# A change to a kernel

A Trainium2 kernel in Tile. Each change is traced through the code before it is run; then its result is given, and at the end why.

## The inputs

From the reference program:

~~~python
kernel_name = 'mk_gnn_preln_d2_gnn_r16_0e59d2'
~~~

The reference program's inputs, by name, type and shape:

~~~text
x: float32 [3125, 256]
src: int32 [103125]
dst: int32 [103125]
edge_type_8: int32 [103125]
L0_gnn_W0: float32 [8, 256, 256]
L0_gnn_b0: float32 [256]
L0_gnn_W1: float32 [8, 256, 256]
L0_gnn_b1: float32 [256]
L1_gnn_W_nb: float32 [256, 256]
L1_gnn_b_nb: float32 [256]
L1_gnn_W_self: float32 [256, 256]
L1_gnn_b_self: float32 [256]
~~~

## The kernel

This version passes the check below. Parts that the changes do not touch are left out, as marked.

~~~python
import math
from contextlib import ExitStack
import concourse.bass as bass
import concourse.tile as tile
from concourse import mybir
from concourse._compat import with_exitstack
F32 = mybir.dt.float32
FR = mybir.dt.float32r
BF = mybir.dt.bfloat16
I32 = mybir.dt.int32
I16 = mybir.dt.int16
AF = mybir.ActivationFunctionType
OP = mybir.AluOpType
AX = mybir.AxisListType
PSUM = bass.MemoryType.PSUM
DRAM = bass.MemoryType.DRAM
N = 3125
D = 256
R = 8
E = 103125
NT = 25
NP = NT * 128
NJ = 806
EP = NJ * 128
GN = 8
NG = (N + 1 + GN - 1) // GN
GC = 3
CAP = GC * 128
GW = NT * GN
EPS = 1e-5
ABOVE = 40.0
BELOW = 75.0
# ... lines 33 to 38 stand in the diff
    return 5.0 * math.sqrt(1e5 * max(q * (1.0 - q), 0.0)) / 33.0 + 4.0
def _chunk_range(j):
    e0, e1 = 128 * j, 128 * j + 127
    lo = e0 / 33.0 - _slack(e0 / E)
    hi = e1 / 33.0 + _slack(min(e1 / E, 1.0))
    return max(int(math.floor(lo)), 0), min(int(math.ceil(hi)), N)
def _windows():
    ws = []
    j = 0
    while j < NJ:
        lo = _chunk_range(j)[0]
        lo = min(lo, NP - 128)
        k = j
        cap = 128 if j < NJ - 64 else 12 if j < NJ - 36 else 6
        while k < min(NJ, j + cap) and _chunk_range(k)[1] <= lo + 127:
            k += 1
        hi = _chunk_range(k - 1)[1]
        ws.append((lo, hi, j, k))
        j = k
    return ws
WINDOWS = _windows()
def _start_range(g):
    c = 33.0 * GN * g
    q = min(c / E, 1.0)
    s = 5.0 * math.sqrt(1e5 * q * (1.0 - q)) + 64.0
    return max(int((c - s) // 128), 0), min(int((c + s) // 128) + 1, NJ)
@with_exitstack
def gnn_kernel(ctx: ExitStack, tc, x, src_c, dst_c, et_c, src_r, dst_r, base, W0, b0, W1, b1,
               WnT, bn, WsT, bs, out):
    nc = tc.nc
    cst = ctx.enter_context(tc.tile_pool(name="cst", bufs=1))
    dr = ctx.enter_context(tc.tile_pool(name="dr", bufs=1, space=DRAM))
    tab0 = dr.tile([N, R * D], F32, name="tab0")
    tab1 = dr.tile([N, R * D], F32, name="tab1")
    pairs = dr.tile([EP, 2], F32, name="pairs")
    adj = dr.tile([NT, 128, NT * 128], F32, name="adj")
# ... lines 75 to 82 stand in the diff
                   allow_small_or_imprecise_dtypes=True)
    dif = cst.tile([128, 384], F32, name="dif")
    nc.gpsimd.iota(dif, pattern=[[1, 384]], base=-128, channel_multiplier=-1,
                   allow_small_or_imprecise_dtypes=True)
    shf = cst.tile([128, 384], F32, name="shf")
    nc.vector.tensor_scalar(shf, dif, 0.0, None, op0=OP.is_equal)
    ident = shf[:, 128:256]
    eps = cst.tile([128, 1], F32, name="eps")
    nc.gpsimd.memset(eps, EPS)
    shift = cst.tile([128, 1], F32, name="shift")
    nc.gpsimd.memset(shift, SHIFT)
    ones = cst.tile([128, 128], F32, name="ones")
    nc.gpsimd.memset(ones, 1.0)
    idx = cst.tile([128, NJ], I32, name="idx")
    dcf = cst.tile([128, NJ], F32, name="dcf")
    dwf = cst.tile([128, NJ], F32, name="dwf")
    bad = cst.tile([1, 1], F32, name="bad")
    fi = cst.tile([1, 1], I32, name="fi")
    fi2 = cst.tile([1, 1], I32, name="fi2")
    nc.vector.memset(fi2, 0)
    def bcast(ap, n):
        return bass.AP(tensor=ap.tensor, offset=ap.offset, ap=[[0, 128], [1, n]])
    bt0 = cst.tile([128, 2, D], F32, name="bt0")
    bt1 = cst.tile([128, 2, D], F32, name="bt1")
    bsn = cst.tile([128, 2, D], F32, name="bsn")
    def split(pool, src, shape, tag):
        hi = pool.tile(shape, FR, name=tag + "h", tag=tag + "h")
        lo = pool.tile(shape, FR, name=tag + "l", tag=tag + "l")
# ... lines 111 to 129 stand in the diff
        mv = pool.tile([128, 2], F32, name="mv")
        nc.vector.bn_aggr(mv, st)
        rs = pool.tile([128, 1], F32, name="rs")
        nc.scalar.activation(rs, mv[:, 1:2], AF.Sqrt, bias=eps)
        nc.vector.reciprocal(rs, rs)
        nm = pool.tile([128, 1], F32, name="nm")
        nc.vector.tensor_scalar(nm, mv[:, 0:1], rs, -1.0, op0=OP.mult, op1=OP.mult)
        nc.scalar.activation(h, xt, AF.Relu, bias=nm, scale=rs)
    def weights(pool, W, eng, later=None):
        hi = pool.tile([128, 2, R * D], FR, name="Wh", tag="Wh")
        lo = pool.tile([128, 2, R * D], FR, name="Wl", tag="Wl")
        for q in range(4):
            raw = pool.tile([128, 2, 512], F32, name="raw", tag="raw", bufs=4)
            for k in range(2):
                eng.dma_start(raw[:, k, :].rearrange("p (r o) -> p r o", r=2),
                              W[2 * q:2 * q + 2, 128 * k:128 * k + 128, :].rearrange("r i o -> i r o"))
            def part(raw=raw, c=slice(512 * q, 512 * q + 512)):
                for k in range(2):
                    nc.scalar.copy(hi[:, k, c], raw[:, k, :])
                    nc.vector.tensor_tensor(lo[:, k, c], raw[:, k, :], hi[:, k, c], op=OP.subtract)
            if later is None:
                part()
            else:
                later.append(part)
        return hi, lo
    def weights_sn(pool):
        hi = pool.tile([128, 2, 2 * D], FR, name="Sh", tag="Sh")
        lo = pool.tile([128, 2, 2 * D], FR, name="Sl", tag="Sl")
# ... lines 158 to 160 left out
        rw = raw.rearrange("p k a o -> p k (a o)")
        nc.scalar.copy(hi, rw)
        nc.vector.tensor_tensor(lo, rw, hi, op=OP.subtract)
        return hi, lo
    def relation_rows(wk, rw, p_tp, p_T, h, W, bt, tab, t):
        hT = transposed(wk, p_tp, h)
        row = rw.tile([128, R * D], F32, name="row", tag="row")
        for q in range(R // 2):
            ps = p_T.tile([128, 512], F32, name="psT", tag="psT")
            products(ps, hT, W, 512 * q, 512 * q + 512)
            pre = rw.tile([128, 512], F32, name="pre", tag="pre")
            nc.vector.tensor_tensor(pre, ps, bt.rearrange("p k o -> p (k o)"), op=OP.add)
            nc.scalar.activation(row[:, 512 * q:512 * q + 512], pre, AF.Relu)
            if t == NT - 1:
                p = N - 128 * t
                nc.sync.dma_start(tab[128 * t:N, 512 * q:512 * q + 512], row[:p, 512 * q:512 * q + 512])
        if t < NT - 1:
            nc.sync.dma_start(tab[128 * t:128 * t + 128, :], row)
    def finish(wk, sm, p_tp, p_T, Wsn, t, agg):
        rows = slice(128 * t, 128 * t + 128)
        xt = wk.tile([128, D], F32, name="xt", tag="xt")
        nc.sync.dma_start(xt, x[rows, :])
        x1 = wk.tile([128, D], F32, name="x1", tag="x1")
        nc.vector.tensor_tensor(x1, agg, xt, op=OP.add)
        nc.sync.dma_start(x1d[rows, :], x1)
        h = wk.tile([128, D], F32, name="h", tag="h")
        layernorm_relu(sm, x1, h)
        nc.sync.dma_start(hd[rows, :], h)
        hT = transposed(wk, p_tp, h)
        ps = p_T.tile([128, 512], F32, name="psT", tag="psT")
        products(ps, hT, Wsn, 0, 512)
        sn = wk.tile([128, 2, D], F32, name="sn", tag="sn")
        nc.vector.tensor_tensor(sn, ps.rearrange("p (k o) -> p k o", k=2), bsn, op=OP.add)
        nc.sync.dma_start(sd[rows, :], sn[:, 0, :])
        nc.sync.dma_start(nbd[rows, :], sn[:, 1, :])
        return x1, h, sn[:, 0, :], sn[:, 1, :]
    starts = cst.tile([1, NG], I32, name="starts")
    with ExitStack() as es:
        w0 = es.enter_context(tc.tile_pool(name="w0", bufs=1))
        wk = es.enter_context(tc.tile_pool(name="wk0", bufs=3))
        sm = es.enter_context(tc.tile_pool(name="sm0", bufs=6))
        pp = es.enter_context(tc.tile_pool(name="prep", bufs=1))
        p_tp = es.enter_context(tc.tile_pool(name="p_tp0", bufs=2, space=PSUM))
        p_T = es.enter_context(tc.tile_pool(name="p_T0", bufs=4, space=PSUM))
        p_f = es.enter_context(tc.tile_pool(name="p_f", bufs=1, space=PSUM))
        def load_x(t):
            xt = wk.tile([128, D], F32, name="xt", tag="xt")
            nc.sync.dma_start(xt, x[128 * t:128 * t + 128, :])
            return xt
        def normalized(t):
            h = wk.tile([128, D], F32, name="h", tag="h")
            layernorm_relu(sm, load_x(t), h)
            return h
        ahead = [normalized(0)]
        W0s = weights(w0, W0, nc.sync)
# ... lines 216 to 218 left out
        for nm in ("d", "s", "e", "dr", "sr"):
            ints[nm] = pp.tile([128, NJ], I32, name="i" + nm)
        stb = pp.tile([1, NG], F32, name="stb")
        def load_edges():
            for nm, srcd in (("d", dst_c), ("s", src_c), ("e", et_c), ("dr", dst_r), ("sr", src_r)):
                nc.gpsimd.dma_start(ints[nm], srcd)
            nc.gpsimd.dma_start(stb, base)
            for bt, lb in ((bt1, (b1, b1)), (bsn, (bs, bn))):
                for k in range(2):
                    nc.gpsimd.dma_start(bt[:, k, :], bcast(lb[k], D))
        def window_offsets():
            nc.vector.tensor_copy(dcf, ints["d"])
            for lo, hi, j0, j1 in WINDOWS:
                nc.vector.tensor_scalar(dwf[:, j0:j1], dcf[:, j0:j1], float(lo), None, op0=OP.subtract)
        def gather_rows():
            nc.vector.scalar_tensor_tensor(idx, ints["s"], 8.0, ints["e"], op0=OP.mult, op1=OP.add)
        def window_test():
            mm = pp.tile([128, 2], F32, name="mm")
            nc.vector.tensor_reduce(mm[:, 0:1], dwf, AX.X, OP.max)
            nc.vector.tensor_reduce(mm[:, 1:2], dwf, AX.X, OP.min)
            nc.vector.tensor_scalar(mm[:, 1:2], mm[:, 1:2], -1.0, 127.0, op0=OP.mult, op1=OP.add)
            mx = pp.tile([128, 1], F32, name="mx")
            nc.vector.tensor_reduce(mx, mm, AX.X, OP.max)
            pm = p_f.tile([1, 128], F32, name="pm", tag="pf")
            nc.tensor.transpose(pm, mx, ident)
            fl = pp.tile([1, 1], F32, name="fl")
            nc.vector.tensor_reduce(fl, pm, AX.X, OP.max)
            nc.vector.tensor_scalar(fi, fl, 127.0, None, op0=OP.is_le)
        def edge_pairs():
            a2, c2 = ints["sr"], ints["dr"]
            pr = pp.tile([128, NJ, 2], F32, name="pr")
            t1 = pp.tile([128, NJ], F32, name="t1")
            t2 = pp.tile([128, NJ], F32, name="t2")
            def quotient(q, v, n):
                nc.vector.tensor_scalar(q, v, 1.0 / n, (n - 1) / (2.0 * n), op0=OP.mult, op1=OP.subtract)
                nc.vector.tensor_scalar(q, q, ROUND, ROUND, op0=OP.add, op1=OP.subtract)
            quotient(t1, a2, 128)
            nc.vector.scalar_tensor_tensor(pr[:, :, 1], t1, -128.0, a2, op0=OP.mult, op1=OP.add)
            quotient(t2, c2, GN)
            nc.vector.scalar_tensor_tensor(t2, t2, float(GW - GN), c2, op0=OP.mult, op1=OP.add)
            nc.vector.scalar_tensor_tensor(pr[:, :, 0], t1, float(GN), t2, op0=OP.mult, op1=OP.add)
            nc.sync.dma_start(pairs.rearrange("(p j) k -> p (j k)", p=128), pr.rearrange("p j k -> p (j k)"))
        cnt = pp.tile([128, NG], F32, name="cnt")
        scr = pp.tile([128, NJ], F32, name="scr")
        def group_counts(g0, g1):
            for g in range(g0, min(g1, NG)):
                j0, j1 = _start_range(g)
                nc.vector.tensor_scalar(scr[:, j0:j1], dcf[:, j0:j1], float(GN * g), None, op0=OP.is_lt,
                                        op1=OP.add, accum_out=cnt[:, g:g + 1])
        def group_starts():
            pc = p_f.tile([1, NG], F32, name="pc", tag="pf")
            nc.tensor.matmul(pc, ones[:, 0:1], cnt, start=True, stop=True)
            nc.vector.tensor_tensor(stb, stb, pc, op=OP.add)
            nc.vector.tensor_scalar(starts, stb, float(EP - CAP), 0.0, op0=OP.min, op1=OP.max)
        steps = {0: load_edges, 3: window_offsets, 4: window_test, 5: gather_rows, 6: edge_pairs, 20: group_starts}
        per_tile = -(-NG // 10)
        for i in range(10):
            steps[8 + i] = lambda i=i: group_counts(i * per_tile, (i + 1) * per_tile)
        for t in range(NT):
            h = ahead.pop(0) if ahead else normalized(t)
            relation_rows(wk, wk, p_tp, p_T, h, W0s, bt0, tab0, t)
            if t in steps:
# ... lines 281 to 295 stand in the diff
            p_w = lay.enter_context(tc.tile_pool(name="p_w", bufs=2, space=PSUM))
            p_c = lay.enter_context(tc.tile_pool(name="p_c", bufs=1, space=PSUM))
# ... lines 298 to 348 stand in the diff
                        g = state["f"]
                        state["f"] = g + 1
                        pg = ag.tile([128, GC, 2], F32, name="pg", tag="pg", bufs=8)
                        st = nc.sync.value_load(starts[0:1, g:g + 1], min_val=0, max_val=EP - CAP)
# ... lines 353 to 400 stand in the diff
            smax = big.tile([128, D], F32, name="smax")
# ... lines 402 to 478 stand in the diff
            r1 = ek.tile([128, 2], F32, name="r1", tag="r1")
            nc.vector.tensor_reduce(r1[:, 0:1], v, AX.XY, OP.max)
            nc.vector.tensor_reduce(r1[:, 1:2], acnt, AX.X, OP.add)
            pr1 = p_tp.tile([1, 2, 128], F32, name="pr1", tag="tp")
            nc.tensor.transpose(pr1[:, 0, :], r1[:, 0:1], ident)
            nc.tensor.transpose(pr1[:, 1, :], r1[:, 1:2], ident)
            f = ek.tile([1, 2], F32, name="f", tag="f")
            nc.vector.tensor_reduce(f[:, 0:1], pr1[:, 0, :], AX.X, OP.max)
            nc.vector.tensor_reduce(f[:, 1:2], pr1[:, 1, :], AX.X, OP.add)
# ... lines 488 to 513 stand in the diff
            ga = es.enter_context(tc.tile_pool(name="ga", bufs=1))
            sm = es.enter_context(tc.tile_pool(name="smg", bufs=4))
            p_g = es.enter_context(tc.tile_pool(name="p_g", bufs=2, space=PSUM))
            p_tp = es.enter_context(tc.tile_pool(name="p_tpg", bufs=1, space=PSUM))
            p_T = es.enter_context(tc.tile_pool(name="p_Tg", bufs=2, space=PSUM))
            W1s = weights(ga, W1, nc.scalar)
            Wsn = weights_sn(ga)
            def aggregate_any(tab):
                tv = tab.rearrange("n (r o) -> (n r) o", o=D)
                acc = ga.tile([128, NT, D], F32, name="accg", tag="accg")
                nc.vector.memset(acc, 0.0)
                with tc.For_i(0, NJ, 1) as j:
                    ix = gl.tile([128, 1], I32, name="ix", tag="ix")
                    nc.vector.tensor_copy(ix, idx[:, bass.ds(j, 1)])
                    dd = gl.tile([128, 1], F32, name="dd", tag="dd")
                    nc.vector.tensor_copy(dd, dcf[:, bass.ds(j, 1)])
# ... lines 530 to 533 left out
                    for t in range(NT):
                        dt_ = gl.tile([128, 1], F32, name="dt_", tag="dt_")
                        nc.vector.tensor_scalar(dt_, dd, float(128 * t), None, op0=OP.subtract)
                        oh = gl.tile([128, 128], F32, name="ohg", tag="ohg")
                        nc.vector.tensor_scalar(oh, iota, dt_, None, op0=OP.is_equal)
                        ps = p_g.tile([128, D], F32, name="psg", tag="psg")
                        nc.tensor.matmul(ps, oh, g, start=True, stop=True)
                        nc.vector.tensor_tensor(acc[:, t, :], acc[:, t, :], ps, op=OP.add)
                return acc
            acc = aggregate_any(tab0)
            for t in range(NT):
                relation_rows(gl, gl, p_tp, p_T, acc[:, t, :], W1s, bt1, tab1, t)
            acc = aggregate_any(tab1)
            for t in range(NT):
                finish(gl, sm, p_tp, p_T, Wsn, t, acc[:, t, :])
    fv2 = nc.values_load(fi2[0:1, 0:1], min_val=0, max_val=1)
    with tc.If(fv2 < 1):
        with ExitStack() as es:
            g1 = es.enter_context(tc.tile_pool(name="g1", bufs=1))
            g2 = es.enter_context(tc.tile_pool(name="g2", bufs=2))
            p_g = es.enter_context(tc.tile_pool(name="p_g1", bufs=4, space=PSUM))
            iots = g1.tile([128, NP], F32, name="iots")
            nc.gpsimd.iota(iots, pattern=[[1, NP]], base=0, channel_multiplier=0,
                           allow_small_or_imprecise_dtypes=True)
            scf = g1.tile([128, NJ], F32, name="scf")
            dgf = g1.tile([128, NJ], F32, name="dgf")
            for dst_f, src_d in ((scf, src_c), (dgf, dst_c)):
                raw = g1.tile([128, NJ], I32, name="rawi", tag="rawi")
                nc.sync.dma_start(raw, src_d)
                nc.vector.tensor_copy(dst_f, raw)
            A = g1.tile([128, NP], F32, name="A")
            nb = g1.tile([128, D], F32, name="nbg")
            mx = g1.tile([128, D], F32, name="mxg")
            den = g1.tile([128, D], F32, name="deng")
            num = g1.tile([128, D], F32, name="numg")
            RB = 25
            def rows(src_d, r, tag):
# ... lines 571 to 578 left out
            for t in range(NT):
                nc.vector.memset(A, 0.0)
                with tc.For_i(0, NJ, 1) as j:
# ... lines 582 to 584 left out
                    nc.vector.tensor_scalar(dc, dgf[:, bass.ds(j, 1)], float(128 * t), None, op0=OP.subtract)
                    od = g2.tile([128, 128], BF, name="od", tag="od")
                    nc.vector.tensor_scalar(od, iota, dc, None, op0=OP.is_equal)
                    os_ = g1.tile([128, NP], BF, name="os_", tag="os_")
                    nc.vector.tensor_scalar(os_, iots, sc, None, op0=OP.is_equal)
                    for c0 in range(0, NP, 512):
                        c1 = min(c0 + 512, NP)
                        ps = p_g.tile([128, 512], F32, name="psn", tag="psn")
# ... lines 593 to 625 left out
                x1 = g1.tile([128, D], F32, name="x1g", tag="x1g")
                nc.sync.dma_start(x1, x1d[128 * t:128 * t + 128, :])
                hh = g1.tile([128, D], F32, name="hhg", tag="hhg")
# ... lines 629 to 637 left out
def layout(x, src, dst, edge_type_8, L0_gnn_W0, L0_gnn_b0, L0_gnn_W1, L0_gnn_b1,
# ... lines 639 to 649 left out
    row = lambda v: v.reshape(128, NJ)
# ... lines 651 to 657 left out
def kernel(**inputs):
# ... lines 659 to 663 left out
    args = [nc.dram_tensor(f"in_{k}_dram", arrays[f"in_{k}_dram"].shape,
                           mybir.dt.from_np(arrays[f"in_{k}_dram"].dtype), kind="ExternalInput").ap()
            for k in _ORDER]
    args.append(nc.dram_tensor("out_0_dram", (NP, D), F32, kind="ExternalOutput").ap())
# ... lines 668 to 671 left out
~~~

## The check

Each version is built for the chip and then run in the instruction-level simulator with its race detector on. The run must end, and the outputs must be finite and agree with the reference within bounds. A version can fail by a data race, a semaphore race, a deadlock, NaN or inf, wrong values, a read of memory that it has not written, or a refusal by the build. The simulator fills memory that was never written with NaN and refuses most reads of bytes that still belong to an earlier tile. Tile gives a tile its slot at its first write; tiles of one tag take their slots in the order in which the code first writes them, while other ready work may be reordered; a deadlock over slots is found when the kernel is built.

## Change 1, to the kernel above

~~~diff
--- before.py
+++ after.py
@@ -33,6 +33,11 @@
 SHIFT = 10.0
 TINY = 1e-36
 ROUND = 12582912.0
+GB = 14
+OB = 10
+AHEAD = 5
+SLOT = 0.58
+TG = 3
 BLOCKS = [3, 3, 3, 3, 3, 3, 2, 2, 1, 2]
 BIG = 3.0e38
 def _slack(q):
@@ -75,8 +80,7 @@
     x1d = dr.tile([NP, D], F32, name="x1d")
     hd = dr.tile([NP, D], F32, name="hd")
     sd = dr.tile([NP, D], F32, name="sd")
-    xzd = dr.tile([NP, D], F32, name="xzd")
-    wd = dr.tile([NP, D], F32, name="wd")
+    xwd = dr.tile([NP, 2 * D], F32, name="xwd")
     nbd = dr.tile([NP, D], F32, name="nbd")
     iota = cst.tile([128, 128], F32, name="iota")
     nc.gpsimd.iota(iota, pattern=[[1, 128]], base=0, channel_multiplier=0,
@@ -111,19 +115,23 @@
         nc.scalar.copy(hi, src)
         nc.vector.tensor_tensor(lo, src, hi, op=OP.subtract)
         return hi, lo
-    def transposed(pool, psp, h):
+    def transposes(psp, h):
         pt = psp.tile([128, 2, 128], F32, name="pt", tag="tp")
         for k in range(2):
             nc.tensor.transpose(pt[:, k, :], h[:, 128 * k:128 * k + 128], ident)
-        return split(pool, pt, [128, 2, 128], "hT")
-    def products(ps, hT, W, c0, c1):
+        return pt
+    def transposed(pool, psp, h):
+        return split(pool, transposes(psp, h), [128, 2, 128], "hT")
+    def products_in(ps, hT, W, c0, c1):
         th, tl = hT
         wh, wl = W
-        ops = []
         for k in range(2):
-            ops += [(th, wh, k), (th, wl, k), (tl, wh, k)]
-        for i, (a, b, k) in enumerate(ops):
-            nc.tensor.matmul(ps, a[:, k, :], b[:, k, c0:c1], start=i == 0, stop=i == len(ops) - 1)
+            for i, (a, b) in enumerate(((th, wh), (th, wl), (tl, wh))):
+                nc.tensor.matmul(ps, a[:, k, :], b[:, k, c0:c1], start=k == 0 and i == 0, stop=k == 1 and i == 2)
+            yield 0.65
+    def products(ps, hT, W, c0, c1):
+        for _ in products_in(ps, hT, W, c0, c1):
+            pass
     def layernorm_relu(pool, xt, h):
         st = pool.tile([128, 6], F32, name="st")
         nc.vector.bn_stats(st, xt)
@@ -281,15 +289,18 @@
                 steps[t]()
     fv = nc.values_load(fi[0:1, 0:1], min_val=0, max_val=1)
     with tc.If(fv > 0) as cond:
-        fast = ExitStack()
-        with fast as fs:
+        with ExitStack() as fs:
+            fs.enter_context(tc.manual_schedule())
             per = fs.enter_context(tc.tile_pool(name="per", bufs=1))
             iotw = per.tile([128, GW], I16, name="iotw")
             nc.gpsimd.iota(iotw, pattern=[[1, GW]], base=0, channel_multiplier=0)
             acnt = per.tile([128, NG], F32, name="acnt")
             nodeg = per.tile([128, NT], F32, name="nodeg")
+            gbuf = [per.tile([128, D + 1], F32, name=f"g{i}") for i in range(GB)]
+            for g in gbuf:
+                nc.vector.memset(g[:, D:D + 1], 1.0)
             lay = fs.enter_context(ExitStack())
-            op_ = lay.enter_context(tc.tile_pool(name="oh", bufs=12))
+            op_ = lay.enter_context(tc.tile_pool(name="oh", bufs=OB))
             wv = lay.enter_context(tc.tile_pool(name="wv", bufs=10))
             wk = lay.enter_context(tc.tile_pool(name="wk", bufs=2))
             sm = lay.enter_context(tc.tile_pool(name="sm", bufs=4))
@@ -298,51 +309,78 @@
             p_tp = lay.enter_context(tc.tile_pool(name="p_tp", bufs=1, space=PSUM))
             p_T = lay.enter_context(tc.tile_pool(name="p_T", bufs=2, space=PSUM))
             p_a = lay.enter_context(tc.tile_pool(name="p_a", bufs=2, space=PSUM))
-            NB = 14
-            gbuf = []
-            for i in range(NB):
-                g = per.tile([128, D + 1], F32, name=f"g{i}")
-                nc.vector.memset(g[:, D:D + 1], 1.0)
-                gbuf.append(g)
-            def aggregate(tab, wid, done, tick):
+            urgent = []
+            later = []
+            clock = {"credit": 0.0}
+            def advance(queue):
+                for g in list(queue):
+                    try:
+                        clock["credit"] -= next(g)
+                    except StopIteration:
+                        queue.remove(g)
+            def tick():
+                clock["credit"] = min(clock["credit"] + SLOT, 2 * SLOT)
+                advance(urgent)
+                while later and clock["credit"] > 0:
+                    head = later[:1]
+                    advance(head)
+                    if not head:
+                        later.pop(0)
+            def drain(queue):
+                while queue:
+                    advance(queue)
+            def tile_sum(nxt, vals, wid):
+                use = [u for u in vals if WINDOWS[u][0] <= min(128 * nxt + 127, N) and WINDOWS[u][1] >= 128 * nxt]
+                pc = p_c.tile([128, D + 1], F32, name="pcm", tag="pcm")
+                for i, u in enumerate(use):
+                    d = WINDOWS[u][0] - 128 * nxt
+                    nc.tensor.matmul(pc[:, :wid], shf[:, 128 - d:256 - d], vals[u][:, :wid],
+                                     start=i == 0, stop=i == len(use) - 1)
+                return pc, 0.43 * len(use)
+            def aggregate(tab, wid, done, each):
                 tv = tab.rearrange("n (r o) -> (n r) o", o=D)
                 vals = {}
-                nxt = 0
+                last = [max(u for u, (l, h, _, _) in enumerate(WINDOWS) if l <= min(128 * t + 127, N) and h >= 128 * t)
+                        for t in range(NT)]
+                pws = {}
+                hot = {}
+                def one_hot(j):
+                    if j < NJ:
+                        hot[j] = op_.tile([128, 128], F32, name="oh", tag="oh")
+                        nc.vector.tensor_scalar(hot[j], iota, dwf[:, j:j + 1], None, op0=OP.is_equal)
+                def window(w, pw):
+                    yield 0
+                    vals[w] = wv.tile([128, D + 1], F32, name="wt", tag="wt")
+                    nc.scalar.copy(vals[w][:, :wid], pw[:, :wid])
+                    yield 0
+                    for t in range(NT):
+                        if last[t] == w:
+                            pc, c = tile_sum(t, vals, wid)
+                            yield c
+                            urgent.append(done(t, pc))
+                for j in range(AHEAD):
+                    one_hot(j)
                 for w, (lo, hi, j0, j1) in enumerate(WINDOWS):
                     pw = p_w.tile([128, D + 1], F32, name="pw", tag="pw")
                     for j in range(j0, j1):
-                        g = gbuf[j % NB]
+                        g = gbuf[j % GB]
                         nc.gpsimd.indirect_dma_start(
                             out=g[:, 0:D], out_offset=None, in_=tv,
                             in_offset=bass.IndirectOffsetOnAxis(ap=idx[:, j:j + 1], axis=0))
-                        oh = op_.tile([128, 128], F32, name="oh", tag="oh")
-                        nc.vector.tensor_scalar(oh, iota, dwf[:, j:j + 1], None, op0=OP.is_equal)
-                        nc.tensor.matmul(pw[:, :wid], oh, g[:, :wid], start=j == j0, stop=j == j1 - 1)
-                        tick(j)
-                    wt = wv.tile([128, D + 1], F32, name="wt", tag="wt")
-                    nc.scalar.copy(wt[:, :wid], pw[:, :wid])
-                    vals[w] = wt
-                    while nxt < NT:
-                        use = [u for u, (l, h, _, _) in enumerate(WINDOWS)
-                               if l <= min(128 * nxt + 127, N) and h >= 128 * nxt]
-                        if use[-1] > w:
-                            break
-                        pc = p_c.tile([128, D + 1], F32, name="pcm", tag="pcm")
-                        for i, u in enumerate(use):
-                            d = WINDOWS[u][0] - 128 * nxt
-                            nc.tensor.matmul(pc[:, :wid], shf[:, 128 - d:256 - d], vals[u][:, :wid],
-                                             start=i == 0, stop=i == len(use) - 1)
-                        done(nxt, pc)
-                        nxt += 1
+                        one_hot(j + AHEAD)
+                        nc.tensor.matmul(pw[:, :wid], hot.pop(j), g[:, :wid], start=j == j0, stop=j == j1 - 1)
+                        each(j)
+                        tick()
+                    urgent.append(window(w, pw))
+                drain(urgent)
             with ExitStack() as es:
                 w1 = es.enter_context(tc.tile_pool(name="w1", bufs=1))
                 rw = es.enter_context(tc.tile_pool(name="rw", bufs=2))
                 ab = es.enter_context(tc.tile_pool(name="ab", bufs=2))
-                ag = es.enter_context(tc.tile_pool(name="ag", bufs=4))
-                es.enter_context(tc.manual_schedule(engines={mybir.EngineType.SP}))
-                later = []
-                W1s = weights(w1, W1, nc.scalar, later)
-                state = {"g": 0, "f": 0, "at": None}
+                ag = es.enter_context(tc.tile_pool(name="ag", bufs=2 * GC))
+                parts = []
+                W1h, W1l = weights(w1, W1, nc.sync, parts)
+                state = {"f": 0, "at": {}}
                 fetched = {}
                 def fetch_pairs(n):
                     while state["f"] < min(n, NG):
@@ -353,48 +391,75 @@
                         nc.sync.dma_start(pg.rearrange("p c k -> p (c k)"),
                                           pairs[bass.ds(st, CAP), :].rearrange("(p c) k -> p (c k)", c=GC))
                         fetched[g] = pg
-                def adjacency_group():
-                    g = state["g"]
-                    state["g"] = g + 1
+                def adjacency_group(g):
                     t, q = divmod(g, 128 // GN)
                     if q == 0:
-                        state["at"] = ab.tile([128, NT, 128], FR, name="at", tag="at")
+                        at = ab.tile([128, NT, 128], FR, name="at", tag="at")
+                        state["at"][t] = at
                         if t == NT - 1:
-                            nc.vector.memset(state["at"].bitcast(F32), 0.0)
-                    at = state["at"]
-                    fetch_pairs(g + 6)
+                            c = GN * (NG - g)
+                            for u in range(NT):
+                                nc.gpsimd.memset(at[:, u, c:].bitcast(F32), 0.0)
+                    at = state["at"][t]
+                    fetch_pairs(g + 5)
                     pg = fetched.pop(g)
                     v = ag.tile([128, GC], F32, name="v", tag="v")
                     nc.vector.tensor_scalar(v, pg[:, :, 0], float(GW * g), None, op0=OP.subtract)
-                    ps = p_a.tile([128, GW], F32, name="psA", tag="psA")
+                    os_ = []
                     for c in range(GC):
                         ol = ag.tile([128, 128], BF, name="ol", tag="ol")
                         nc.vector.tensor_scalar(ol, iotw[:, 0:128], pg[:, c, 1:2], None, op0=OP.is_equal)
                         ov = ag.tile([128, GW], BF, name="ov", tag="ov")
                         nc.vector.tensor_scalar(ov, iotw, v[:, c:c + 1], None, op0=OP.is_equal)
+                        os_.append((ol, ov))
+                    yield 0
+                    ps = p_a.tile([128, GW], F32, name="psA", tag="psA")
+                    for c, (ol, ov) in enumerate(os_):
                         nc.tensor.matmul(ps, ol, ov, start=c == 0, stop=c == GC - 1)
+                    yield 0.27
                     nc.scalar.activation(at[:, :, GN * q:GN * q + GN], ps.rearrange("p (a b) -> p a b", b=GN),
                                          AF.Copy, accum_out=acnt[:, g:g + 1])
                     if q == 128 // GN - 1 or g == NG - 1:
                         for h in range(5):
+                            yield 0
                             nc.sync.dma_start(adj[t, :, 640 * h:640 * h + 640],
                                               at[:, 5 * h:5 * h + 5, :].rearrange("p a b -> p (a b)").bitcast(F32))
-                def tick_a(j):
-                    if later and j >= 12 and j % 6 == 0:
-                        later.pop(0)()
-                    while state["g"] < NG and state["g"] < NG * (j - 8) / (NJ - 60):
-                        adjacency_group()
+                def each_a(j):
+                    if parts and j >= 6 and j % 5 == 0:
+                        parts.pop(0)()
+                    while state["n"] < NG and state["n"] < NG * (j - 6) / (NJ - 40):
+                        urgent.append(adjacency_group(state["n"]))
+                        state["n"] += 1
+                state["n"] = 0
                 def after_a(t, pc):
                     h1 = wk.tile([128, D], F32, name="h", tag="h")
                     nc.scalar.copy(h1, pc[:, 0:D])
                     nc.vector.tensor_scalar(nodeg[:, t:t + 1], pc[:, D:D + 1], 0.0, None, op0=OP.is_equal)
-                    relation_rows(wk, rw, p_tp, p_T, h1, W1s, bt1, tab1, t)
-                aggregate(tab0, D + 1, after_a, tick_a)
-            fin = fs.enter_context(ExitStack())
-            big = fin.enter_context(tc.tile_pool(name="big", bufs=1))
-            tbl = fin.enter_context(tc.tile_pool(name="tbl", bufs=2))
-            ek = fin.enter_context(tc.tile_pool(name="ek", bufs=2))
-            aq = fin.enter_context(tc.tile_pool(name="aq", bufs=4))
+                    yield 0
+                    pt = transposes(p_tp, h1)
+                    yield 0.22
+                    hh, hl = split(wk, pt, [128, 2, 128], "hT")
+                    yield 0
+                    row = rw.tile([128, R * D], F32, name="row", tag="row")
+                    for q in range(R // 2):
+                        ps = p_T.tile([128, 512], F32, name="psT", tag="psT")
+                        yield from products_in(ps, (hh, hl), (W1h, W1l), 512 * q, 512 * q + 512)
+                        pre = rw.tile([128, 512], F32, name="pre", tag="pre")
+                        nc.vector.tensor_tensor(pre, ps, bt1.rearrange("p k o -> p (k o)"), op=OP.add)
+                        yield 0
+                        c = slice(512 * q, 512 * q + 512)
+                        nc.scalar.activation(row[:, c], pre, AF.Relu)
+                        if t == NT - 1:
+                            p = N - 128 * t
+                            nc.sync.dma_start(tab1[128 * t:N, c], row[:p, c])
+                    if t < NT - 1:
+                        yield 0
+                        nc.sync.dma_start(tab1[128 * t:128 * t + 128, :], row)
+                aggregate(tab0, D + 1, after_a, each_a)
+            big = fs.enter_context(tc.tile_pool(name="big", bufs=1))
+            tbl = fs.enter_context(tc.tile_pool(name="tbl", bufs=2))
+            ek = fs.enter_context(tc.tile_pool(name="ek", bufs=2))
+            aq = fs.enter_context(tc.tile_pool(name="aq", bufs=4))
             Wsn = weights_sn(big)
             acc = big.tile([128, NT, 512], F32, name="acc")
             M0 = big.tile([128, D], F32, name="M0")
@@ -402,77 +467,129 @@
             smin = big.tile([128, D], F32, name="smin")
             first = [sum(BLOCKS[:i]) for i in range(len(BLOCKS))]
             block_of = [i for i, n in enumerate(BLOCKS) for _ in range(n)]
+            final = len(BLOCKS) - 1
             tabs = {}
-            jobs = []
-            def reference_max(s):
-                pt = p_tp.tile([128, 2, 128], F32, name="pt", tag="tp")
-                for k in range(2):
-                    nc.tensor.transpose(pt[:, k, :], s[:, 128 * k:128 * k + 128], ident)
-                mcol = ek.tile([128, 2], F32, name="mcol", tag="mcol")
-                nc.vector.tensor_reduce(mcol, pt, AX.X, OP.max)
-                dg = ek.tile([128, D], F32, name="dg", tag="dg")
-                for k in range(2):
-                    nc.vector.tensor_scalar(dg[:, 128 * k:128 * k + 128], ident, mcol[:, k:k + 1], None, op0=OP.mult)
-                pM = p_c.tile([128, D], F32, name="pM", tag="pcm")
-                nc.tensor.matmul(pM, ones, dg, start=True, stop=True)
-                nc.scalar.copy(M0, pM)
-            def partial(b, t, po, fresh=True):
+            emitted = {"n": 0}
+            def partial(b, av, po, fresh):
                 th, tl = tabs[b]
                 n = BLOCKS[b]
-                a = aq.tile([128, max(BLOCKS), 128], FR, name="a", tag="a")
-                av = a[:, :n, :].rearrange("p a b -> p (a b)")
-                nc.sync.dma_start(av.bitcast(F32), adj[t, :, 128 * first[b]:128 * (first[b] + n)])
                 for u in range(n):
-                    nc.tensor.matmul(po, a[:, u, :], th[:, u, :], start=fresh and u == 0, stop=False)
-                    nc.tensor.matmul(po, a[:, u, :], tl[:, u, :], start=False, stop=u == n - 1)
-            def run_job():
-                b, t = jobs.pop(0)
-                po = p_a.tile([128, 512], F32, name="po", tag="psA")
-                partial(b, t, po)
-                if b == 0:
-                    nc.scalar.copy(acc[:, t, :], po)
-                else:
-                    nc.vector.tensor_tensor(acc[:, t, :], acc[:, t, :], po, op=OP.add)
+                    nc.tensor.matmul(po, av[:, u, :], th[:, u, :], start=fresh and u == 0, stop=False)
+                    nc.tensor.matmul(po, av[:, u, :], tl[:, u, :], start=False, stop=u == n - 1)
+                    yield 0.43
+            def jobs(b):
+                n = BLOCKS[b]
+                loaded = {}
+                def load(t):
+                    if t < NT:
+                        a = aq.tile([128, max(BLOCKS), 128], FR, name="a", tag="a")
+                        loaded[t] = a
+                        nc.sync.dma_start(a[:, :n, :].rearrange("p a b -> p (a b)").bitcast(F32),
+                                          adj[t, :, 128 * first[b]:128 * (first[b] + n)])
+                load(0)
+                load(1)
+                prev = None
+                for t in range(NT):
+                    load(t + 2)
+                    po = p_a.tile([128, 512], F32, name="po", tag="psA")
+                    yield from partial(b, loaded.pop(t), po, True)
+                    if b == 0:
+                        nc.scalar.copy(acc[:, t, :], po)
+                    else:
+                        nc.vector.tensor_tensor(acc[:, t, :], acc[:, t, :], po, op=OP.add)
+                emitted["n"] = b + 1
             def after_b(t, pc):
-                x1, h, s, nb = finish(wk, sm, p_tp, p_T, Wsn, t, pc[:, 0:D])
-                xz = wk.tile([128, D], F32, name="xz", tag="xz")
-                nc.vector.scalar_tensor_tensor(xz, h, nodeg[:, t:t + 1], x1, op0=OP.mult, op1=OP.add)
-                nc.sync.dma_start(xzd[128 * t:128 * t + 128, :], xz)
+                rows = slice(128 * t, 128 * t + 128)
                 p = min(128, N - 128 * t)
+                xt = wk.tile([128, D], F32, name="xt", tag="xt")
+                nc.sync.dma_start(xt, x[rows, :])
+                yield 0
+                yield 0
+                x1 = wk.tile([128, D], F32, name="x1", tag="x1")
+                nc.vector.tensor_tensor(x1, pc[:, 0:D], xt, op=OP.add)
+                st = sm.tile([128, 6], F32, name="st")
+                nc.vector.bn_stats(st, x1)
+                mv = sm.tile([128, 2], F32, name="mv")
+                nc.vector.bn_aggr(mv, st)
+                yield 0
+                nc.sync.dma_start(x1d[rows, :], x1)
+                rs = sm.tile([128, 1], F32, name="rs")
+                nc.scalar.activation(rs, mv[:, 1:2], AF.Sqrt, bias=eps)
+                yield 0
+                nc.vector.reciprocal(rs, rs)
+                nm = sm.tile([128, 1], F32, name="nm")
+                nc.vector.tensor_scalar(nm, mv[:, 0:1], rs, -1.0, op0=OP.mult, op1=OP.mult)
+                yield 0
+                h = wk.tile([128, D], F32, name="h", tag="h")
+                nc.scalar.activation(h, x1, AF.Relu, bias=nm, scale=rs)
+                yield 0
+                nc.sync.dma_start(hd[rows, :], h)
+                pt = transposes(p_tp, h)
+                xw = wk.tile([128, 2, D], F32, name="xw", tag="xw")
+                nc.vector.scalar_tensor_tensor(xw[:, 0, :], h, nodeg[:, t:t + 1], x1, op0=OP.mult, op1=OP.add)
+                yield 0.22
+                hT = split(wk, pt, [128, 2, 128], "hT")
+                yield 0
+                ps = p_T.tile([128, 512], F32, name="psT", tag="psT")
+                yield from products_in(ps, hT, Wsn, 0, 512)
+                sn = wk.tile([128, 2, D], F32, name="sn", tag="sn")
+                nc.vector.tensor_tensor(sn, ps.rearrange("p (k o) -> p k o", k=2), bsn, op=OP.add)
+                s, nb = sn[:, 0, :], sn[:, 1, :]
+                yield 0
+                nc.sync.dma_start(sd[rows, :], s)
+                nc.sync.dma_start(nbd[rows, :], nb)
                 if t == 0:
-                    nc.vector.tensor_copy(smax, s)
-                    nc.vector.tensor_copy(smin, s)
-                    reference_max(s)
-                else:
-                    nc.vector.tensor_tensor(smax[:p], smax[:p], s[:p], op=OP.max)
-                    nc.vector.tensor_tensor(smin[:p], smin[:p], s[:p], op=OP.min)
-                wf = wk.tile([128, 2, D], F32, name="wf", tag="wf")
-                nc.vector.tensor_tensor(wf[:, 0, :], nb, M0, op=OP.add)
-                nc.vector.tensor_tensor(wf[:, 1, :], nb, M0, op=OP.add)
-                nc.vector.tensor_tensor(wf[:, 0, :], wf[:, 0, :], wf[:, 1, :], op=OP.subtract)
-                nc.scalar.activation(wf[:, 1, :], wf[:, 0, :], AF.Exp)
-                nc.sync.dma_start(wd[128 * t:128 * t + 128, :], wf[:, 1, :])
+                    pt = transposes(p_tp, s)
+                    mcol = ek.tile([128, 2], F32, name="mcol", tag="mcol")
+                    nc.vector.tensor_reduce(mcol, pt, AX.X, OP.max)
+                    dg = ek.tile([128, D], F32, name="dg", tag="ex")
+                    for k in range(2):
+                        nc.vector.tensor_scalar(dg[:, 128 * k:128 * k + 128], ident, mcol[:, k:k + 1], None, op0=OP.mult)
+                    yield 0
+                    pM = p_c.tile([128, D], F32, name="pM", tag="pcm")
+                    nc.tensor.matmul(pM, ones, dg, start=True, stop=True)
+                    yield 0.43
+                    nc.scalar.copy(M0, pM)
+                    yield 0
                 b = block_of[t]
                 i = t - first[b]
                 if i == 0:
+                    while later and emitted["n"] < b - 1:
+                        for _ in later.pop(0):
+                            pass
                     tabs[b] = [tbl.tile([128, max(BLOCKS), 512], FR, name=n, tag=n) for n in ("th", "tl")]
                 th, tl = tabs[b]
                 ex = ek.tile([128, 512], F32, name="ex", tag="ex")
                 nc.vector.tensor_tensor(ex[:, 0:D], s, M0, op=OP.subtract)
                 if p < 128:
                     nc.vector.tensor_scalar(ex[:, 0:D], ex[:, 0:D], ABOVE, None, op0=OP.min)
+                yield 0
                 nc.scalar.activation(ex[:, 0:D], ex[:, 0:D], AF.Exp, bias=shift)
+                wf = wk.tile([128, 2, D], F32, name="wf", tag="wf")
+                nc.vector.tensor_tensor(wf[:, 0, :], nb, M0, op=OP.add)
+                nc.vector.tensor_tensor(wf[:, 1, :], nb, M0, op=OP.add)
+                nc.vector.tensor_tensor(wf[:, 0, :], wf[:, 0, :], wf[:, 1, :], op=OP.subtract)
+                yield 0
+                nc.scalar.activation(xw[:, 1, :], wf[:, 0, :], AF.Exp)
                 nc.vector.tensor_tensor(ex[:, D:], ex[:, 0:D], h, op=OP.mult)
+                yield 0
+                nc.sync.dma_start(xwd[rows, :], xw.rearrange("p k o -> p (k o)"))
                 nc.scalar.copy(th[:, i, :], ex)
+                yield 0
                 nc.vector.tensor_tensor(tl[:, i, :], ex, th[:, i, :], op=OP.subtract)
-                if i == BLOCKS[b] - 1 and b < len(BLOCKS) - 1:
-                    jobs.extend((b, u) for u in range(NT))
-            def tick_b(j):
-                if jobs and (j % 3 == 0 or j > 760):
-                    run_job()
-            aggregate(tab1, D, after_b, tick_b)
-            while jobs:
-                run_job()
+                if t == 0:
+                    nc.vector.tensor_copy(smax, s)
+                    nc.vector.tensor_copy(smin, s)
+                else:
+                    nc.vector.tensor_tensor(smax[:p], smax[:p], s[:p], op=OP.max)
+                    nc.vector.tensor_tensor(smin[:p], smin[:p], s[:p], op=OP.min)
+                yield 0
+                if i == BLOCKS[b] - 1 and b < final:
+                    later.append(jobs(b))
+            aggregate(tab1, D, after_b, lambda j: None)
+            while later:
+                for _ in later.pop(0):
+                    pass
             v = ek.tile([128, 2, D], F32, name="v2", tag="ex")
             nc.vector.scalar_tensor_tensor(v[:, 0, :], smax, ABOVE, M0, op0=OP.subtract, op1=OP.subtract)
             nc.vector.scalar_tensor_tensor(v[:, 1, :], M0, BELOW, smin, op0=OP.subtract, op1=OP.subtract)
@@ -488,26 +605,38 @@
             nc.vector.tensor_scalar(f[:, 0:1], f[:, 0:1], 0.0, None, op0=OP.is_le)
             nc.vector.tensor_scalar(f[:, 1:2], f[:, 1:2], float(EP), None, op0=OP.is_equal)
             nc.vector.tensor_tensor(fi2, f[:, 0:1], f[:, 1:2], op=OP.mult)
-            b = len(BLOCKS) - 1
             tails = [(p_a, "psA"), (p_T, "psT"), (p_a, "psA"), (p_T, "psT"), (p_w, "pw"), (p_w, "pw")]
+            nf = BLOCKS[final]
+            pend = []
+            def finish_tile(t, num, den, xz):
+                nc.gpsimd.tensor_tensor(num, num, den, op=OP.mult)
+                nc.gpsimd.tensor_tensor(num, num, xz, op=OP.add)
+                nc.sync.dma_start(out[128 * t:128 * t + 128, :], num)
             for t in range(NT):
-                xz = ek.tile([128, D], F32, name="xzo", tag="xzo", bufs=3)
-                nc.sync.dma_start(xz, xzd[128 * t:128 * t + 128, :])
-                w = ek.tile([128, D], F32, name="w", tag="w", bufs=3)
-                nc.scalar.dma_start(w, wd[128 * t:128 * t + 128, :])
+                if t % TG == 0:
+                    n = min(TG, NT - t)
+                    a = aq.tile([128, TG, nf, 128], FR, name="af", tag="af", bufs=2)
+                    nc.sync.dma_start(a[:, :n].rearrange("p t a b -> p t (a b)").bitcast(F32),
+                                      adj[t:t + n, :, 128 * first[final]:128 * NT].rearrange("t p c -> p t c"))
+                    xws = aq.tile([128, TG, 2, D], F32, name="xws", tag="xws", bufs=2)
+                    nc.sync.dma_start(xws[:, :n].rearrange("p t k o -> p t (k o)"),
+                                      xwd[128 * t:128 * (t + n), :].rearrange("(t p) c -> p t c", p=128))
+                xz, w = xws[:, t % TG, 0, :], xws[:, t % TG, 1, :]
                 pool, tag = tails[t % len(tails)]
                 po = pool.tile([128, 512], F32, name="po", tag=tag)
                 nc.tensor.matmul(po, ident, acc[:, t, :], start=True, stop=False)
-                partial(b, t, po, False)
-                num = ek.tile([128, D], F32, name="num", tag="num", bufs=3)
+                for _ in partial(final, a[:, t % TG], po, False):
+                    pass
+                num = ek.tile([128, D], F32, name="num", tag="num", bufs=4)
                 nc.scalar.copy(num, po[:, D:])
-                den = ek.tile([128, D], F32, name="den", tag="den", bufs=3)
+                den = ek.tile([128, D], F32, name="den", tag="den", bufs=4)
                 nc.vector.scalar_tensor_tensor(den, po[:, 0:D], TINY, w, op0=OP.max, op1=OP.mult)
                 nc.vector.reciprocal(den, den)
                 nc.gpsimd.tensor_tensor(num, num, w, op=OP.mult)
-                nc.gpsimd.tensor_tensor(num, num, den, op=OP.mult)
-                nc.gpsimd.tensor_tensor(num, num, xz, op=OP.add)
-                nc.sync.dma_start(out[128 * t:128 * t + 128, :], num)
+                if pend:
+                    finish_tile(*pend.pop())
+                pend.append((t, num, den, xz))
+            finish_tile(*pend.pop())
     with cond.Else():
         with ExitStack() as es:
             gl = es.enter_context(tc.tile_pool(name="gl", bufs=2))
~~~

### Trace

**Step 1. Hunks in order.**
- Constants GB=14, OB=10, AHEAD=5, SLOT, TG=3.
- DRAM: `xzd` and `wd` become `xwd` [NP, 512].
- `transposed` and `products` split into `transposes` and generator `products_in`.
- `tc.manual_schedule()` covers the whole fast branch; `gbuf` is built earlier; `oh` goes from 12 to 10.
- New `urgent`, `later`, `tick`, `drain`, `tile_sum`; `aggregate` touches `oh`, `wt`, `pw`, `pcm`.
- Phase A: `ag` bufs=6, W1 loaded on sync, generator `adjacency_group`, partial gpsimd memset, generator `after_a`.
- Phase B: jobs with prefetch (`a`, bufs=4), generator `after_b`, `xw`, `dg` under tag `ex`.
- Tail: `af` and `xws` loaded three tiles at a time, `finish_tile` one tile late, `num`/`den` bufs=4.

**Step 2. Matmul helpers.** Old order per k was (th,wh), (th,wl), (tl,wh). The new one is the same, with `start=k == 0 and i == 0` and `stop=k == 1 and i == 2`. `products` exhausts the generator, so the prologue and Else branch get six matmuls as before.

**Step 3. One-hots.** Before the loop 0..4 are written. Trip j writes j+5, then `hot.pop(j)` feeds the matmul, so six are live against ten slots. At j=801 and later `if j < NJ` skips; trip 805 pops hot[805], made at trip 800. Balanced.

**Step 4. `pw`, two slots.** The copy is emitted on the second advance after a window ends. Could a short window let a third `pw` overtake it? Window 0 runs to about chunk 29 (hi of chunk 29 is near 130, over 127), window 1 to about 54, window 2 to about 78. Middle windows hold about 17 chunks. From 770 the cap is 6; only the last window can be shorter, and `drain(urgent)` follows it. Two slots suffice.

**Step 5. `pcm`, one slot, the dangerous one.** With PE in program order, a second `tile_sum` emitted before the first's reader could stall PE while ACT waits on a later PE result. Relative to a window's end: sum at advance 3, `urgent.append(done(...))` at 4, first run of `done` at 5 because `list(queue)` is a snapshot. `after_a` reads at 5; `after_b` yields twice and reads at 7. Can two tiles share one `last`? Window starts advance by under 128 nodes, so ordinary tiles do not.
The end needs numbers. Chunk 794: e0/33 = 3079.8, slack about 9.7, lo 3070. Chunk 795 gives about 3074, capped to 3072. Thus `last[23]` starts at 794 or earlier and, capped at 6, ends by 800. At least six chunks remain before the final window ends. Tile 24's sum comes at 9 or later, after tile 23's read at 7.

**Step 6. `pM`, also tag `pcm`.** In `after_b(0)` it is the 13th advance, so 17 after the window end, with the M0 copy one later. The next sum comes after window 2, about 24+3 = 27 advances on. It fits. M0 is written before `ex` and `wf` read it in the same generator, and later generators come behind.

**Step 7. Other lifetimes.** `after_b` takes under 20 advances and tiles are about 33 chunks apart. Tiles 23 and 24 can overlap, holding two of `h`, `x1`, `xw`, `sn`, against bufs=2. Tile 22's last window starts near 762 at the latest and ends by about 774; tile 23's ends at 795 or later, so three do not overlap. `psT` has at most one live tile per generator, with two slots. `tp` is written and read on neighbouring advances, and the two chains are at least six apart. `wv`: the last tiles need at most five or six values of ten.

**Step 8. Adjacency.** NG=391. The test `n < 391*(j-6)/766` opens about one group per two chunks; at j=805 the bound exceeds 391, so every group is queued, then drained. Each group writes three `ol` and three `ov`, used on the next advance; six slots. `psA` lives one advance. `fetch_pairs(g + 5)` keeps five `pg` of eight. `at` has two slots, and its stores end within a few advances of group 15.
Is tile 24 fully written? At g=384, c = 8*(391-384) = 56; gpsimd clears 56:128 for each u, and seven activations fill 0:56. Together they cover 128 columns. The memset targets SBUF through an F32 view, which GpSimd may write.

**Step 9. W1.** Four raw tiles with bufs=4 are loaded at once; parts run at j=10, 15, 20, 25. The first use is in `after_a(0)`, past j=54. Written in time.

**Step 10. Jobs and tables.** `tbl` has two slots per tag. At block b, `emitted["n"] < b - 1` forces job b-2 out: b=2 needs n=1 (job 0), b=9 needs n=8 (job 7). The forced loop continues a half-run generator from `later.pop(0)`; it is not itself executing, because `after_b` runs from `urgent`. In `tick` a finished head is removed from `head` and then from `later`. `load(t + 2)` makes three live `a` of four. Job 8 is finished by `while later`. `acc` starts with block 0's copy, then adds.

**Step 11. Tail.** BLOCKS sum to 25, first[9]=23, nf=2, source columns 2944:3200, matching `a[:, :n]`. The last trip, t=24, has n=1. `xwd` holds `xw[:,0]`, equal to h*nodeg+x1, and `xw[:,1]`, the Exp, in the order the tail slices them. The rearranges keep partitions in dim 0. `pend` keeps one older `xws`, `num`, `den` alive: two, two and two live, within 2, 4 and 4. The final `finish_tile` stores tile 24. `num` is multiplied by w before being deferred. Pool's multiplies are elementwise on SBUF, with no PSUM operand.

**Step 12. Space, phase B.** Bytes: cst about 21.7k, per about 16.9k, oh 5.1k, wv about 10.6k, wk 22.5k, sm 0.5k, big 66.6k, tbl 24.6k, ek about 12.5k, aq 6144+6144+12288 = 24.6k. The sum is about 205.5k against about 212,800 usable (the Trainium skill's SBUF page gives about 208 KiB), about 7k spare. Phase A is near 175k. PSUM: 2+1+1+2+2 = 8 banks.

**Step 13. Memory order.** `tab1`, `adj`, `xwd` are Tile DRAM tiles; their writers are emitted before readers, since each `aggregate` ends with `drain`. `gbuf` column D is memset before any matmul. The removed block held no explicit waits. The lines left out around the fallback cannot be checked for `xzd` or `wd`; no printed line outside the diff uses them.

**Step 14. Weighing.** No fault was found. The riskiest access is the single `pcm` slot under fixed order, closed by the 6-chunk cap, which puts tile 24's sum after tile 23's read. The residual risk is a slot lifetime at the tail or tight SBUF. The forecast is a pass.

Verdict before the run: it passes the check (chance of passing: 84 in 100).

### Result

The version passed the check.

## Why change 1 passed

A near version deadlocked:

~~~text
DeadlockException: Deadlock detected!
Tile th_28813 (needed by I-28833, InstTensorCopy from kernel.py::570) is waiting for a slot of tag 'th' (without tag= or offset=, a tile's tag is its name) of pool 'tbl' (bufs=2); all of that tag's slots are held by th_27813, th_28566.
If the tiles on a line above must be live at the same time, raise bufs= for their tag or give some of them another tag.
  line 788, in kernel: with tile.TileContext(nc) as tc:
~~~

From that version to this one:

~~~diff
--- before.py
+++ after.py
@@ -313,8 +313,6 @@
             later = []
             clock = {"credit": 0.0}
-            def advance(queue, limit):
+            def advance(queue):
                 for g in list(queue):
-                    if limit and clock["credit"] <= 0:
-                        return
                     try:
                         clock["credit"] -= next(g)
@@ -323,9 +321,13 @@
             def tick():
                 clock["credit"] = min(clock["credit"] + SLOT, 2 * SLOT)
-                advance(urgent, False)
-                advance(later, True)
+                advance(urgent)
+                while later and clock["credit"] > 0:
+                    head = later[:1]
+                    advance(head)
+                    if not head:
+                        later.pop(0)
             def drain(queue):
                 while queue:
-                    advance(queue, False)
+                    advance(queue)
             def tile_sum(nxt, vals, wid):
                 use = [u for u in vals if WINDOWS[u][0] <= min(128 * nxt + 127, N) and WINDOWS[u][1] >= 128 * nxt]
@@ -468,4 +470,5 @@
             final = len(BLOCKS) - 1
             tabs = {}
+            emitted = {"n": 0}
             def partial(b, av, po, fresh):
                 th, tl = tabs[b]
@@ -495,4 +498,5 @@
                     else:
                         nc.vector.tensor_tensor(acc[:, t, :], acc[:, t, :], po, op=OP.add)
+                emitted["n"] = b + 1
             def after_b(t, pc):
                 rows = slice(128 * t, 128 * t + 128)
@@ -551,4 +555,7 @@
                 i = t - first[b]
                 if i == 0:
+                    while later and emitted["n"] < b - 1:
+                        for _ in later.pop(0):
+                            pass
                     tabs[b] = [tbl.tile([128, max(BLOCKS), 512], FR, name=n, tag=n) for n in ("th", "tl")]
                 th, tl = tabs[b]
@@ -581,5 +588,7 @@
                     later.append(jobs(b))
             aggregate(tab1, D, after_b, lambda j: None)
-            drain(later)
+            while later:
+                for _ in later.pop(0):
+                    pass
             v = ek.tile([128, 2, D], F32, name="v2", tag="ex")
             nc.vector.scalar_tensor_tensor(v[:, 0, :], smax, ABOVE, M0, op0=OP.subtract, op1=OP.subtract)
~~~

The place most easily broken is the `tbl` pool: `bufs=2` for `th` and `tl`, with one pair written per block. The matmuls in `jobs(b)` must read block b's pair before block b+2's pair can take its slot. The whole branch runs under `tc.manual_schedule()`. If the copy into the third `th` is emitted before the remaining matmuls of the oldest job, the slot very likely never comes free.

The line that keeps it right is `while later and emitted["n"] < b - 1`, run before `tabs[b]` is replaced by new tiles. It exhausts job b-2, which sets `emitted["n"]` to b-1. Block 2 therefore waits for job 0, and block 9 for job 7.

The near version had no such guard. Its `advance(later, True)` gave turns to every queued job, and only while credit was positive. The message shows the result: `th_28813`, needed by the InstTensorCopy I-28833 (likely `nc.scalar.copy(th[:, i, :], ex)`), finds both slots held by `th_27813` and `th_28566`. Serving only `later[:1]` also finishes the oldest job first; whether that alone would suffice was not run. The two-slot count comes from the code and the message, and the message names the slot rule.

On a chip. No chip run of this version is shown, and a pass in the simulator leaves that open.

The trace in hindsight. The forecast was right. Step 10 decided it: it follows `emitted["n"] < b - 1` for blocks 2 and 9 and closes the two-slot question. Step 14 ranks the single `pcm` slot as riskiest, while the near version failed at `th`.

Step 7 is false in a detail: "`after_b` takes under 20 advances". Tile 0 has nineteen yields and ends on the twentieth; other tiles end on the seventeenth. The conclusion there stands.

Step 7's "five or six values" was given without a count. Step 12 rests on left-out lines for the raw tile of `weights_sn`. The pass settles the doubts about slot lifetimes and space.

To carry over. When deferred generators read tiles from a rotating tag under a fixed schedule, check that code forces the oldest reader to be fully emitted before the tile that reuses its slot is first written, whatever the pacing credit says.
